# A change to a kernel

A Trainium2 kernel in raw Bass. Each change is traced through the code before it is run; then its result is given, and at the end why.

## The inputs

The reference program's inputs, by name, type and shape:

~~~text
x: float32 [4, 1024, 512]
cond_1024: float32 [4, 512]
mask_BxS_bf1: bool [4, 1024]
L0_cond_torus_dist: float32 [1, 1024, 1024]
L0_cond_ln1_g: float32 [512]
L0_cond_ln1_b: float32 [512]
L0_cond_Wqkv: float32 [512, 1536]
L0_cond_Wout: float32 [512, 512]
L0_cond_torus_scale: float32 [16]
L0_cond_ln2_g: float32 [512]
L0_cond_ln2_b: float32 [512]
L0_cond_W1: float32 [512, 2048]
L0_cond_b1: float32 [2048]
L0_cond_W2: float32 [2048, 512]
L0_cond_b2: float32 [512]
L0_cond_Wt: float32 [512, 1024]
L0_cond_bt: float32 [1024]
L1_cond_g1: float32 [512]
L1_cond_w_ada1: float32 [1024, 512]
L1_cond_b_ada1: float32 [1024]
L1_cond_w_qkv: float32 [1536, 512]
L1_cond_b_qkv: float32 [1536]
L1_cond_w_proj: float32 [512, 512]
L1_cond_b_proj: float32 [512]
L1_cond_g2: float32 [512]
L1_cond_w_ada2: float32 [1024, 512]
L1_cond_b_ada2: float32 [1024]
L1_cond_w_fc1: float32 [2048, 512]
L1_cond_b_fc1: float32 [2048]
L1_cond_w_fc2: float32 [512, 2048]
L1_cond_b_fc2: float32 [512]
~~~

## The kernel

This version passes the check below. Parts that the changes do not touch are left out, as marked.

~~~python
from contextlib import ExitStack
import concourse.bass as bass
from concourse import mybir
F32, F32R, BF16, U8 = mybir.dt.float32, mybir.dt.float32r, mybir.dt.bfloat16, mybir.dt.uint8
ACT, ALU, AX = mybir.ActivationFunctionType, mybir.AluOpType, mybir.AxisListType
P = 128
B, L, D, H, F = 4, 1024, 512, 16, 2048
HD = D // H
T = B * L
DC, FC, LT = D // P, F // P, L // P
BLK = 512
NBLK, TPB = T // BLK, BLK // P
# ... lines 13 to 20 left out
    def up(self, by=1):
        self.n += by
        return self.h, by
# ... lines 24 to 26 left out
    def wait_ge(self, sem, value):
        value += sem.base
        if value > self.seen.get(sem, 0):
            self.e.wait_ge(sem.h, value)
            self.seen[sem] = value
    def settle(self):
        self.wait_ge(self.own, self.own.n - self.own.base)
class Ring:
    def __init__(self, bufs):
        self.bufs, self.n, self.freed, self.at = bufs, 0, [()] * len(bufs), {}
    def take(self, eng, key, *freed):
# ... lines 38 to 42 left out
        self.at[key] = self.bufs[k]
        return self.bufs[k]
class Loads:
    def __init__(self, bufs, sems):
        self.bufs, self.sems, self.n, self.freed, self.at = bufs, sems, 0, [()] * len(bufs), {}
    def take(self, eng, key, n_dma, *freed):
# ... lines 49 to 53 left out
        self.at[key] = self.bufs[k], self.sems[k], self.sems[k].n - self.sems[k].base + 16 * n_dma
        return self.bufs[k], self.sems[k]
    def ready(self, eng, key):
        buf, sem, value = self.at[key]
# ... lines 58 to 63 left out
        k, before = i % len(self.bufs), i // len(self.bufs)
# ... lines 65 to 77 left out
        self.sp = Engine(nc.sync, self.new_sem())
# ... lines 79 to 83 left out
        self.K, self.nc, self.name, self.sems, self.n = K, K.nc, name, [], 0
# ... lines 85 to 112 left out
def stage_qkv0(K):
    nc, a, pe, dve, act, pool, sp = K.nc, K.a, K.pe, K.dve, K.act, K.pool, K.sp
    with Stage(K, "A") as S:
# ... lines 116 to 118 left out
        hT = S.sb("hT", [P, DC, BLK])
        hi = [S.sb(f"hThi{i}", [P, DC, BLK], F32R) for i in range(2)]
        lo = [S.sb(f"hTlo{i}", [P, DC, BLK], F32R) for i in range(2)]
# ... lines 122 to 124 left out
        qst = S.stores("qstage", 4, [P, 2, BLK], F32R, 2)
        vst = S.stores("vstage", 2, [P, D])
        ps_r = S.ps_ring("pA", 7, [P, BLK])
# ... lines 128 to 137 left out
        def load_x(i):
            x, s = xs.take(sp, i, 1, (s_turned, DC * (i + 1)))
            nc.sync.dma_start(x[:], x_rows[i * BLK:(i + 1) * BLK, :].rearrange("(t p) d -> p t d", p=P)).then_inc(*s.up(16))
# ... lines 141 to 143 left out
        def sync_program():
# ... lines 145 to 153 left out
            for i in range(NBLK):
                if i + 2 < NBLK:
                    load_x(i + 2)
                for j in range(2 * DC):
# ... lines 158 to 160 left out
                    for n, part in enumerate(("hi", "lo")):
                        nc.sync.dma_start(K.qk_s[w, part][c * P:(c + 1) * P, i * BLK:(i + 1) * BLK],
                                          buf[:, n, :].bitcast(F32)).then_inc(*s.up(16))
                for t in range(TPB):
                    buf, s = vst.of(TPB * i + t)
                    sp.wait_ge(s_v, TPB * i + t + 1)
                    nc.sync.dma_start(K.v_s[i * BLK + t * P:i * BLK + (t + 1) * P, :], buf[:]).then_inc(*s.up(16))
            qst.done(sp)
            vst.done(sp)
        def turn(i):
            x = xs.at[i][0]
# ... lines 172 to 177 left out
        def tensor_program():
# ... lines 179 to 185 left out
            for i in range(NBLK):
                h, l = hi[i % 2], lo[i % 2]
                pe.wait_ge(s_lo, i + 1)
                for j in range(2 * DC + TPB):
                    if j == 6 and i + 1 < NBLK:
# ... lines 191 to 210 left out
        def w_split_lo(j):
            dve.wait_ge(s_whi, j + 1)
            cols = slice(j * D, (j + 1) * D)
            nc.vector.tensor_tensor(w_lo[:, :, cols], wtmp.at[j][0][:], w_hi[:, :, cols], ALU.subtract).then_inc(*s_wlo.up())
        def modulate(i):
            b = i * BLK // L
            act.wait_ge(s_mod, 1)
            act.wait_ge(s_lo, i)
            for c in range(DC):
                act.wait_ge(s_turned, DC * i + c + 1)
                nc.scalar.activation(hT[:, c, :], ps_r.at["turned", i, c][:], ACT.Identity, bias=K.B0[:, c, b:b + 1],
                                     scale=K.G0[:, c, b:b + 1]).then_inc(*s_hT.up())
        def scalar_program():
# ... lines 224 to 229 left out
            for i in range(NBLK):
                for j in range(2 * DC):
                    if j == 6 and i + 1 < NBLK:
# ... lines 233 to 235 left out
                    nc.scalar.activation(sg[:, 0, :], ps_r.at["mm", i, j][:], ACT.Copy,
                                         scale=-INV_SQRT_HD if j < DC else 1.0).then_inc(*s_qhi.up())
                for t in range(TPB):
                    vg = vst.room(act, TPB * i + t)
                    act.wait_ge(s_mm, (2 * DC + TPB) * i + 2 * DC + t + 1)
                    nc.scalar.activation(vg[:], ps_r.at["mm", i, 2 * DC + t][:], ACT.Copy).then_inc(*s_v.up())
        def stats(i):
# ... lines 243 to 250 left out
            nc.vector.tensor_scalar(v, mv[:, :, 1], 1.0, LN_EPS, ALU.mult, ALU.add).then_inc(*s_var.up())
        def normalise(i):
            x, mv = xs.at[i][0], mean[i % 2]
# ... lines 254 to 259 left out
            nc.vector.tensor_scalar(t_, t_, -0.5, 1.5, ALU.mult, ALU.add).then_inc(*dve.own.up())
# ... lines 261 to 271 left out
        def vector_program():
# ... lines 273 to 279 left out
            nc.vector.tensor_tensor(tp[:], pt[:], btT[:].unsqueeze(2).to_broadcast([P, 2 * DC, B]), ALU.add).then_inc(*dve.own.up())
            dve.settle()
            nc.vector.tensor_scalar(tp[:, 0:DC, :], tp[:, 0:DC, :], 1.0, None, ALU.add).then_inc(*dve.own.up())
# ... lines 283 to 286 left out
            nc.vector.tensor_tensor(K.B0[:], K.B0[:], tp[:, DC:, :], ALU.add).then_inc(*s_mod.up())
            nc.vector.tensor_scalar(K.cpad[:], mkr8[:], -NEG, NEG, ALU.mult, ALU.add).then_inc(*dve.own.up())
# ... lines 289 to 291 left out
            for i in range(NBLK):
                for j in range(2 * DC):
                    sg = qst.bufs[(2 * DC * i + j) % len(qst.bufs)]
                    dve.wait_ge(s_qhi, 2 * DC * i + j + 1)
                    nc.vector.scalar_tensor_tensor(sg[:, 1, :], ps_r.at["mm", i, j][:], -INV_SQRT_HD if j < DC else 1.0, sg[:, 0, :],
                                                   ALU.mult, ALU.subtract).then_inc(*s_qlo.up())
                    if i + 1 < NBLK and j == 1:
                        stats(i + 1)
                    if i + 1 < NBLK and j == 3:
                        normalise(i + 1)
                if i + 1 < NBLK:
                    low_half(i + 1)
        def gpsimd_program():
# ... lines 305 to 311 left out
            for i in range(NBLK):
# ... lines 313 to 329 left out
def stage_attention(K, lay):
    nc, a, pe, dve, act, pool, sp = K.nc, K.a, K.pe, K.dve, K.act, K.pool, K.sp
# ... lines 332 to 335 left out
    with Stage(K, f"T{lay}") as S:
# ... lines 337 to 363 left out
        def load_pair(p):
# ... lines 365 to 370 left out
            for n, (qp, kp) in enumerate((("hi", "hi"), ("hi", "lo"), ("lo", "hi"))):
                rows = slice(n * HD, (n + 1) * HD)
                nc.sync.dma_start(qs[rows, :, :].bitcast(F32), part("q", qp)).then_inc(*s_q.up(16))
                nc.sync.dma_start(ks[rows, :, :].bitcast(F32), part("k", kp)).then_inc(*s_k.up(16))
# ... lines 375 to 401 left out
        def score(s):
# ... lines 403 to 406 left out
            for g in range(L // BLK):
                op = nc.tensor.matmul(ps[:, g * BLK:(g + 1) * BLK], qs[0:rows_s, j, t * P:(t + 1) * P],
                                      ks[0:rows_s, j, g * BLK:(g + 1) * BLK], start=True, stop=True)
# ... lines 410 to 449 left out
        def copy_turned(s, g, engine):
# ... lines 451 to 456 left out
            dst, src = pT[n % 2][:, g * HALF:(g + 1) * HALF, t * P:(t + 1) * P], pt_r.at["turn", s, g][:]
# ... lines 458 to 482 left out
        def minimum(s):
# ... lines 484 to 491 left out
            if bias:
                dve.wait_ge(s_bias, s + 1)
                nc.vector.tensor_tensor_reduce(sn[:], sp_r.at[s][:], bt[s % 2][:], 1.0, 3.4e38, ALU.add, ALU.min, m).then_inc(*s_min.up())
            else:
                nc.vector.tensor_scalar(sn[:], sp_r.at[s][:], 1.0, None, ALU.mult, ALU.min, m).then_inc(*s_min.up())
        def output(n):
# ... lines 498 to 500 left out
            sm, ps = sums[n % 5], pt_r.at["out", n]
            dve.wait_ge(s_rec, n + 1)
            dve.wait_ge(s_ovT, n + 1)
            hc = slice(h % GRP * HD, (h % GRP + 1) * HD)
# ... lines 505 to 541 left out
def rstd_start(K, v, var, scale, eps, s_var):
    K.nc.vector.tensor_scalar(v, var, scale, eps, ALU.mult, ALU.add).then_inc(*s_var.up())
def rstd_pow(K, r, v, s_pow):
    K.nc.gpsimd.tensor_tensor(r, v, K.mhalf[:, 0:1], ALU.pow).then_inc(*s_pow.up())
def rstd_end(K, v, r, t):
# ... lines 547 to 549 left out
    nc.vector.tensor_scalar(t, t, -0.5, 1.5, ALU.mult, ALU.add).then_inc(*dve.own.up())
# ... lines 551 to 554 left out
SHAPE = {"qkv": (D, 3 * D), "proj": (D, D), "fc1": (D, F), "fc2": (F, D), "ada1": (D, 2 * D), "ada2": (D, 2 * D)}
TERN_ORDER = ((4, "ada1"), (5, "ada2"), (0, "qkv"), (1, "proj"), (2, "fc1"), (3, "fc2"))
CH = 2 * D
def pieces(n):
    rows, cols = SHAPE[n]
    wide = CH if cols % CH == 0 else D
    tall = CH // wide
    return [(slice(c * P, (c + tall) * P), slice(n0, n0 + wide), wide)
            for c in range(0, rows // P, tall) for n0 in range(0, cols, wide)]
N_MLP_W = F // 256
def stage_mlp0(K):
    nc, a, pe, dve, act, pool, sp = K.nc, K.a, K.pe, K.dve, K.act, K.pool, K.sp
    outer = ExitStack()
    with outer:
        sb = lambda name, shape, dt=F32: outer.enter_context(nc.sbuf_tensor(name, shape, dt))
        w1h, w1l = sb("w1h", [P, DC, F], F32R), sb("w1l", [P, DC, F], F32R)
        w2h, w2l = sb("w2h", [P, FC, D], F32R), sb("w2l", [P, FC, D], F32R)
# ... lines 572 to 574 left out
def stage_outproj(K, w1h, w1l, w2h, w2l, raw_b):
    nc, a, pe, dve, act, pool, sp = K.nc, K.a, K.pe, K.dve, K.act, K.pool, K.sp
    with Stage(K, "C") as S:
# ... lines 578 to 580 left out
        o_l, x_l = S.loads("oC", 3, [P, D]), S.loads("xC", 5, [P, D])
# ... lines 582 to 591 left out
        s_To, s_oh, s_ol, s_mm, s_x, s_bn, s_ag, s_rs, s_xh, s_Tx, s_hT, s_hi, s_lo, s_xb = (S.sem() for _ in range(14))
        TAIL = 9
        pieces_w = [(a["L0_cond_Wout"][c * P:(c + 2) * P, :], wo_hi[:, c:c + 2, :], wo_lo[:, c:c + 2, :], 2, D) for c in (0, 2)]
        for j in range(N_MLP_W):
            cols = slice(j * 256, (j + 1) * 256)
# ... lines 597 to 606 left out
        def split_lo(j):
            _, hi_w, lo_w, _, n = pieces_w[j]
            dve.wait_ge(s_whi, j + 1)
            nc.vector.tensor_tensor(lo_w, raw.at[j][0][:].rearrange("p (c n) -> p c n", n=n), hi_w, ALU.subtract).then_inc(*s_wlo.up())
# ... lines 611 to 613 left out
        def load_x(i):
            x, s = x_l.take(sp, i, 1, (s_xh, i + 1), (s_xb, i + 1))
            nc.sync.dma_start(x[:], a["x"].rearrange("b l d -> (b l) d")[i * P:(i + 1) * P, :]).then_inc(*s.up(16))
        def sync_program():
# ... lines 618 to 626 left out
            for s in range(NT + TAIL):
# ... lines 628 to 633 left out
                if 0 <= s - 4 < NT:
                    i = s - 4
                    sp.wait_ge(s_xb, i + 1)
                    buf, sem = xb.of(i)
                    nc.sync.dma_start(K.x1_s[i * P:(i + 1) * P, :], buf[:]).then_inc(*sem.up(16))
                if 0 <= s - 7 < NT:
                    i = s - 7
                    rows = slice(i * P, (i + 1) * P)
                    sp.wait_ge(s_lo, i + 1)
                    for buf_r, half in ((hi, "hi"), (lo, "lo")):
                        buf, sem = buf_r.of(i)
                        nc.sync.dma_start(K.h2_s[half][:, rows].rearrange("(c p) t -> p c t", p=P), buf[:].bitcast(F32)).then_inc(*sem.up(16))
# ... lines 646 to 674 left out
        def o_high(i):
# ... lines 676 to 678 left out
            nc.scalar.activation(oh[i % 2][:], po_r.at[i][:].rearrange("p (c t) -> p c t", t=P), ACT.Copy).then_inc(*s_oh.up())
        def affine(i):
# ... lines 681 to 684 left out
            for c in range(DC):
                op = nc.scalar.activation(hT[i % 2][:, c, :], px_r.at[i][:, c * P:(c + 1) * P], ACT.Identity,
# ... lines 687 to 704 left out
        def o_low(i):
# ... lines 706 to 708 left out
            nc.vector.tensor_tensor(ol[i % 2][:], po_r.at[i][:].rearrange("p (c t) -> p c t", t=P), oh[i % 2][:],
# ... lines 710 to 714 left out
        def residual(i):
            x = x_l.ready(dve, i)
            dve.wait_ge(s_mm, i + 1)
            nc.vector.tensor_tensor(x[:], pm_r.at[i][:], x[:], ALU.add).then_inc(*s_x.up())
        def normalise(i):
# ... lines 720 to 723 left out
            nc.vector.tensor_scalar(xh[i % 2][:], x_l.at[i][0][:], t[:, 6:7], t[:, 9:10], ALU.subtract, ALU.mult).then_inc(*s_xh.up())
        def vector_program():
            split_lo(0)
            split_lo(1)
            for s in range(NT + TAIL):
                if 0 <= s - 2 < NT:
                    i = s - 2
                    dve.wait_ge(s_x, i + 1)
                    nc.vector.bn_stats(st[i % 8][:, 0:6], x_l.at[i][0][:]).then_inc(*s_bn.up())
# ... lines 733 to 746 left out
        def inverse_root(i):
# ... lines 748 to 750 left out
            nc.gpsimd.tensor_scalar(v, t[:, 7:8], 1.0, LN_EPS, ALU.mult, ALU.add).then_inc(*pool.own.up())
# ... lines 752 to 756 left out
            nc.gpsimd.tensor_scalar(w, w, -0.5, 1.5, ALU.mult, ALU.add).then_inc(*pool.own.up())
            pool.settle()
            nc.gpsimd.tensor_tensor(r, r, w, ALU.mult).then_inc(*s_rs.up())
        def gpsimd_program():
            pool.wait_ge(s_vec, 48)
            for i in range(NT):
                inverse_root(i)
                buf = xb.room(pool, i)
                nc.gpsimd.tensor_tensor(buf[:], x_l.at[i][0][:], b2b[:], ALU.add).then_inc(*s_xb.up())
# ... lines 766 to 770 left out
def stage_fc0(K, w1h, w1l, w2h, w2l, raw_b):
    nc, a, pe, dve, act, pool, sp = K.nc, K.a, K.pe, K.dve, K.act, K.pool, K.sp
    LAG = 2
    with Stage(K, "M") as S:
        raw = Loads(raw_b, [S.sem() for _ in range(2)])
        b1T = S.sb("b1T", [P, FC])
        hi_l, lo_l = S.loads("mhi", 2, [P, DC, BLK], F32R), S.loads("mlo", 2, [P, DC, BLK], F32R)
        gf = [S.sb(f"gf{i}", [P, BLK]) for i in range(2)]
        gh = [S.sb(f"gh{i}", [P, BLK], F32R) for i in range(3)]
        gl = [S.sb(f"gl{i}", [P, BLK], F32R) for i in range(3)]
        bpb, xb2 = S.sb("bpb", [P, D]), S.sb("xb2", [P, D])
        s_bpb, s_xb, s_xbst = S.sem(), S.sem(), S.sem()
        x_l = S.loads("xM", 4, [P, D])
        tern = S.stores("tern", 2, [P, 2 * D], BF16)
        pf_r = S.ps_ring("pf", 3, [P, BLK])
        pacc = [S.ps(f"pacc{i}", [P, D]) for i in range(4)]
        misc = S.ps("pmisc", [P, D])
        asum, wsc = S.sb("asum", [P, 16]), S.sb("wsc", [P, 1])
        cn2, cm2, cs, ct2 = S.sb("cn2", [64, D]), S.sb("cm", [64, 1]), S.sb("cs", [B, 1]), S.sb("ct", [64, 2])
        cn, cm = cn2[0:B, :], cm2[0:B, :]
        half_rows = [slice(32 * half, 32 * half + B) for half in range(2)]
        cqT = S.sb("cqT", [P, DC, B], BF16)
        s_b1, s_cond, s_em, s_emst = S.sem(), S.sem(), S.sem(), S.sem()
        s_f1, s_gf, s_gh, s_gl, s_f2, s_x2, s_xst = (S.sem() for _ in range(7))
        s_asum, s_tot, s_totr, s_tern, s_raw, s_cn, s_cT, s_cq, s_ada, s_emb, s_embr = (S.sem() for _ in range(11))
        work = []
        for i, n in TERN_ORDER:
            work += [("sum", i, n, c, piece) for c, piece in enumerate(pieces(n))]
            work.append(("mean", i, n, 0, None))
            work += [("tern", i, n, c, piece) for c, piece in enumerate(pieces(n))]
            if n.startswith("ada"):
                work.append(("emb", i, n, 0, None))
        at = {}
        n_raw = n_tern = 0
        for kind, i, n, c, piece in work:
            if kind in ("sum", "tern"):
                at[kind, n, c] = n_raw
                n_raw += 1
            if kind == "tern":
                at["store", n, c] = n_tern
                n_tern += 1
        N_STEP = NBLK * FC
        def load_h2(i):
            cols = slice(i * BLK, (i + 1) * BLK)
            for r, half in ((hi_l, "hi"), (lo_l, "lo")):
                buf, s = r.take(sp, i, 1, (s_f1, FC * (i + 1)))
                nc.sync.dma_start(buf[:].bitcast(F32), K.h2_s[half][:, cols].rearrange("(c p) t -> p c t", p=P)).then_inc(*s.up(16))
        def sync_work(kind, i, n, c, piece):
            if kind == "emb":
                j = i - 4
                sp.wait_ge(s_emb, 2 * j + 2)
                for half, r in enumerate(half_rows):
                    nc.sync.dma_start(K.emb_s[j + 1][:, half, :], cn2[r, :]).then_inc(*s_emst.up(16))
                if j == 0:
                    sp.wait_ge(s_emst, 32)
                    load_ada_bias("L1_cond_b_ada2")
                return
            if kind == "mean":
                return
            rows, cols, wide = piece
            buf, s = raw.take(sp, (kind, n, c), 1, (s_raw, at[kind, n, c] + 1))
            nc.sync.dma_start(buf[:].rearrange("p (c n) -> p c n", n=wide), a[SRC[n]][rows, cols].rearrange("(c p) n -> p c n", p=P)).then_inc(*s.up(16))
        def load_ada_bias(name):
            for half, r in enumerate(half_rows):
                nc.sync.dma_start(cn2[r, :], a[name][half * D:(half + 1) * D].partition_broadcast(B)).then_inc(*s_em.up(16))
        def sync_store(kind, i, n, c, piece):
            if kind != "tern" or n.startswith("ada"):
                return
            rows, cols, wide = piece
            k = at["store", n, c]
            buf, s = tern.of(k)
            sp.wait_ge(s_tern, k + 1)
            nc.sync.dma_start(K.tern_s[n][rows, cols].rearrange("(c p) n -> p c n", p=P),
                              buf[:].rearrange("p (c n) -> p c n", n=wide)).then_inc(*s.up(16))
        def sync_program():
            load_h2(0)
            nc.sync.dma_start(b1T[:], a["L0_cond_b1_cols"]).then_inc(*s_b1.up(16))
            nc.sync.dma_start(bpb[:], a["L1_cond_b_proj"].partition_broadcast(P)).then_inc(*s_bpb.up(16))
            for r in half_rows:
                nc.sync.dma_start(cn2[r, :], a["cond_1024"]).then_inc(*s_cond.up(16))
            sync_work(*work[0])
            for u in range(N_STEP):
                i, f = divmod(u, FC)
                if u == 1:
                    sp.wait_ge(s_cT, 1)
                    load_ada_bias("L1_cond_b_ada1")
                if f == 0 and i > 0:
                    store_x2(i - 1)
                if u + 1 < len(work):
# ... lines 860 to 886 stand in the diff
            ps = pf_r.take(pe, u, (s_gf, u + 1))
            for n, (w, x) in enumerate(((w1h, h), (w1h, l), (w1l, h))):
                for d in range(DC):
                    op = nc.tensor.matmul(ps[:], w[:, d, f * P:(f + 1) * P], x[:, d, :], start=n + d == 0, stop=n == 2 and d == DC - 1)
            op.then_inc(*s_f1.up())
        def fc2(u):
            i, f = divmod(u, FC)
            h, l = gh[u % 3], gl[u % 3]
            pe.wait_ge(s_gl, u + 1)
            for t in range(TPB):
                if f == 0:
                    pe.wait_ge(s_x2, TPB * (i - 1) + t + 1 if i else 0)
                for n, (x, w) in enumerate(((h, w2h), (h, w2l), (l, w2h))):
                    op = nc.tensor.matmul(pacc[t][:], x[:, t * P:(t + 1) * P], w[:, f, :], start=f == 0 and n == 0, stop=f == FC - 1 and n == 2)
                op.then_inc(*s_f2.up())
        def tensor_work(kind, i, n, c, piece):
            if kind == "mean":
                q = [m for _, m in TERN_ORDER].index(n)
                pe.wait_ge(s_asum, sum(len(pieces(m)) for _, m in TERN_ORDER[:q + 1]))
                if q >= 2:
                    pe.wait_ge(s_totr, q)
                    pe.wait_ge(s_embr, 4)
                elif q == 1:
                    pe.wait_ge(s_embr, 2)
                else:
                    pe.wait_ge(s_cq, 1)
                nc.tensor.matmul(misc[:, 0:len(pieces(n))], K.ones[:], asum[:, 0:len(pieces(n))], start=True, stop=True).then_inc(*s_tot.up())
            if kind == "tern" and n.startswith("ada"):
                k = at["store", n, c]
                pe.wait_ge(s_tern, k + 1)
                pe.wait_ge(s_totr, i - 3)
                for half in range(2):
                    op = nc.tensor.matmul(misc[32 * half:32 * half + B, :], cqT[:, c, :], tern.of(k)[0][:, half * D:(half + 1) * D],
                                          start=c == 0, stop=c == DC - 1)
                op.then_inc(*s_ada.up())
        def tensor_program():
            pe.wait_ge(s_cn, 1)
            for c in range(DC):
                op = nc.tensor.matmul(misc[:, c * B:(c + 1) * B], cn[:, c * P:(c + 1) * P], K.ident[0:B, 0:B], start=True, stop=True)
            op.then_inc(*s_cT.up())
            for u in range(N_STEP + LAG):
                if u < N_STEP:
                    fc1(u)
                if u >= LAG:
                    fc2(u - LAG)
                if 1 <= u <= len(work):
                    tensor_work(*work[u - 1])
        def scalar_program():
            act.wait_ge(s_b1, 16)
            for u in range(N_STEP):
                f = u % FC
                act.wait_ge(s_f1, u + 1)
                if u >= 2:
                    act.wait_ge(s_gl, u - 1)
                nc.scalar.activation(gf[u % 2][:], pf_r.at[u][:], ACT.Gelu_apprx_tanh, bias=b1T[:, f:f + 1]).then_inc(*s_gf.up())
                if u >= 3:
                    act.wait_ge(s_f2, TPB * (u - 2))
                act.wait_ge(s_gf, u + 1)
                nc.scalar.activation(gh[u % 3][:], gf[u % 2][:], ACT.Copy).then_inc(*s_gh.up())
        def vector_work(kind, i, n, c, piece):
            q = [m for _, m in TERN_ORDER].index(n)
            if kind == "sum":
                buf = raw.ready(dve, (kind, n, c))
                if c == 0 and q:
                    dve.wait_ge(s_tot, q)
                nc.vector.tensor_reduce(asum[:, c:c + 1], buf[:], AX.X, ALU.add, apply_absolute_value=True).then_inc(*s_asum.up())
                dve.wait_ge(s_asum, s_asum.n - s_asum.base)
                nc.vector.engine_nop().then_inc(*s_raw.up())
            elif kind == "mean":
                rows, cols = SHAPE[n]
                w = K.wmean[:, i:i + 1]
                dve.wait_ge(s_tot, q + 1)
                nc.vector.tensor_reduce(w, misc[:, 0:len(pieces(n))], AX.X, ALU.add).then_inc(*s_totr.up())
                dve.wait_ge(s_totr, q + 1)
                nc.vector.tensor_scalar(w, w, 1.0 / (rows * cols), Q_EPS, ALU.mult, ALU.max).then_inc(*dve.own.up())
                dve.settle()
                nc.vector.reciprocal(wsc[:], w).then_inc(*dve.own.up())
                dve.settle()
            elif kind == "tern":
                buf, k = raw.ready(dve, (kind, n, c)), at["store", n, c]
                nc.vector.tensor_scalar(buf[:], buf[:], wsc[:], ROUND, ALU.mult, ALU.add).then_inc(*dve.own.up())
                dve.settle()
                nc.vector.tensor_scalar(buf[:], buf[:], ROUND, 1.0, ALU.subtract, ALU.min).then_inc(*dve.own.up())
                dve.settle()
                if k >= 2:
                    m, cc = tern_of[k - 2]
                    if m.startswith("ada"):
                        dve.wait_ge(s_ada, k - 1)
                    else:
                        tern_room(k)
                nc.vector.tensor_scalar(tern.of(k)[0][:], buf[:], -1.0, None, ALU.max).then_inc(*s_tern.up())
                dve.wait_ge(s_tern, k + 1)
                nc.vector.engine_nop().then_inc(*s_raw.up())
            else:
                j = i - 4
                dve.wait_ge(s_em, 32 * (j + 1))
                dve.wait_ge(s_ada, DC * (j + 1))
                for r in half_rows:
                    nc.vector.tensor_scalar(ct2[r, j:j + 1], cm2[r, :], K.wmean[r, i:i + 1], 1.0 / 127.0, ALU.mult, ALU.mult).then_inc(*dve.own.up())
                dve.settle()
                for half, r in enumerate(half_rows):
                    nc.vector.scalar_tensor_tensor(cn2[r, :], misc[r, :], ct2[r, j:j + 1], cn2[r, :],
                                                   ALU.mult, ALU.add).then_inc(*s_embr.up())
                    dve.wait_ge(s_embr, 2 * j + half + 1)
                    nc.vector.tensor_scalar(cn2[r, :], cn2[r, :], 1.0 if half == 0 else 0.0, None, ALU.add).then_inc(*s_emb.up())
        tern_of = {k: (n, c) for (kind, n, c), k in at.items() if kind == "store"}
        n_ada = 2 * DC
        def tern_room(k):
# ... lines 995 to 1000 stand in the diff
                nc.vector.tensor_reduce(cm2[r, :], cn2[r, :], AX.X, ALU.max, apply_absolute_value=True).then_inc(*dve.own.up())
            dve.settle()
            for r in half_rows:
                nc.vector.tensor_scalar(cm2[r, :], cm2[r, :], Q_EPS, None, ALU.max).then_inc(*dve.own.up())
            dve.settle()
            nc.vector.reciprocal(cs[:], cm).then_inc(*dve.own.up())
            dve.settle()
            nc.vector.tensor_scalar(cs[:], cs[:], 127.0, None, ALU.mult).then_inc(*dve.own.up())
            dve.settle()
            nc.vector.tensor_scalar(cn, cn, cs[:, 0:1], ROUND, ALU.mult, ALU.add).then_inc(*dve.own.up())
            dve.settle()
            nc.vector.tensor_scalar(cn, cn, ROUND, 127.0, ALU.subtract, ALU.min).then_inc(*s_cn.up())
            dve.wait_ge(s_cT, 1)
            nc.vector.tensor_copy(cqT[:], misc[:, 0:DC * B].rearrange("p (c b) -> p c b", b=B)).then_inc(*s_cq.up())
            for u in range(N_STEP + LAG):
                if u < N_STEP:
                    dve.wait_ge(s_gh, u + 1)
                    if u >= 3:
                        dve.wait_ge(s_f2, TPB * (u - 2))
                    nc.vector.tensor_tensor(gl[u % 3][:], gf[u % 2][:], gh[u % 3][:], ALU.subtract).then_inc(*s_gl.up())
                i, f = divmod(u - LAG, FC)
                if u >= LAG and f == FC - 1:
                    for t in range(TPB):
# ... lines 1024 to 1038 stand in the diff
        vector_program()
def load_ada(K, S, i, s_g, s_b):
    nc, sp = K.nc, K.sp
    G, Sh, gg = S.sb(f"Gada{i}", [P, B, D]), S.sb(f"Sada{i}", [P, B, D]), S.sb(f"gada{i}", [P, D])
    nc.sync.dma_start(gg[:], K.a[f"L1_cond_g{i}"].partition_broadcast(P)).then_inc(*s_g.up(16))
    def load(b):
        nc.sync.dma_start(G[:, b, :], K.emb_s[i][b, 0, :].partition_broadcast(P)).then_inc(*s_b[b].up(16))
        nc.sync.dma_start(Sh[:, b, :], K.emb_s[i][b, 1, :].partition_broadcast(P)).then_inc(*s_b[b].up(16))
    def ready(b, s_G):
        K.pool.wait_ge(s_g, 16)
        K.pool.wait_ge(s_b[b], 32)
        nc.gpsimd.tensor_tensor(G[:, b, :], G[:, b, :], gg[:], ALU.mult).then_inc(*s_G.up())
    return G, Sh, load, ready
def step_of(K, src, step, sc, s_step):
    nc, dve = K.nc, K.dve
    nc.vector.tensor_reduce(step, src, AX.X, ALU.max, apply_absolute_value=True).then_inc(*dve.own.up())
    dve.settle()
    nc.vector.tensor_scalar(step, step, Q_EPS, 1.0 / 127.0, ALU.max, ALU.mult).then_inc(*dve.own.up())
    dve.settle()
    nc.vector.reciprocal(sc, step).then_inc(*s_step.up())
def stage_qkv1(K):
    nc, a, pe, dve, act, pool, sp = K.nc, K.a, K.pe, K.dve, K.act, K.pool, K.sp
    with Stage(K, "D") as S:
        wq = S.sb("wtqkv", [P, DC, 3 * D], BF16)
        bT, bqT, bvb = S.sb("bqkT", [P, 2 * DC]), S.sb("bqT", [P, DC]), S.sb("bvb", [P, D])
        x_l = S.loads("xD", 6, [P, D])
        xn, jk = [S.sb(f"xnD{i}", [P, D]) for i in range(4)], [S.sb(f"jkD{i}", [P, D]) for i in range(3)]
        junk = S.sb("sqD", [P, D])
        xq = [S.sb(f"xqD{i}", [P, D], BF16) for i in range(3)]
        sm = [S.sb(f"smD{i}", [P, 8]) for i in range(8)]
        dg = [S.sb(f"dgD{i}", [P, P]) for i in range(3)]
        xT = [S.sb(f"xTD{i}", [P, DC, BLK], BF16) for i in range(3)]
        tb = [S.sb(f"TbD{i}", [P, 2, BLK]) for i in range(2)]
        dq = [S.sb(f"dqD{i}", [P, TPB]) for i in range(3)]
        tm = [S.sb(f"tmD{i}", [P, BLK]) for i in range(3)]
        qst, vst = S.stores("qstageD", 4, [P, 2, BLK], F32R, 2), S.stores("vstageD", 2, [P, D])
        ps_r, pt_r, pb = S.ps_ring("pD", 4, [P, BLK]), S.ps_ring("ptD", 2, [P, DC * P], BF16), [S.ps(f"pbD{i}", [P, BLK]) for i in range(2)]
        s_w, s_b, s_g, s_sq, s_var, s_pow, s_xn, s_xm, s_step, s_jk, s_xq, s_dq, s_dg = (S.sem() for _ in range(13))
        s_T, s_xT, s_bc, s_tb, s_mm, s_tm, s_qhi, s_qlo, s_v, s_G, s_bq = (S.sem() for _ in range(11))
        s_ada = [S.sem() for _ in range(B)]
        N_GRP = 2 * DC + TPB
        TAIL = 9
        def load_x(i):
            x, s = x_l.take(sp, i, 1, (s_xn, i + 1))
            nc.sync.dma_start(x[:], K.x2_s[i * P:(i + 1) * P, :]).then_inc(*s.up(16))
        nc.sync.dma_start(bT[:], a["L1_cond_b_qkv_cols"][:, 0:2 * DC]).then_inc(*s_b.up(16))
        nc.sync.dma_start(bvb[:], a["L1_cond_b_qkv"][2 * D:3 * D].partition_broadcast(P)).then_inc(*s_b.up(16))
        G, Sh, load_b, ready_b = load_ada(K, S, 1, s_g, s_ada)
        def groups(s):
            i, q = divmod(s - 7, TPB)
            return [(i, j) for j in range(3 * q, 3 * q + 3)] if 0 <= i < NBLK else []
        def sync_program():
            load_x(0)
            load_b(0)
            for i in range(1, 4):
                load_x(i)
            nc.sync.dma_start(wq[:], K.tern_s["qkv"].rearrange("(c p) n -> p c n", p=P)).then_inc(*s_w.up(16))
            for b in range(1, B):
                load_b(b)
            for s in range(NT + TAIL):
                if s + 4 < NT:
                    load_x(s + 4)
                for i, j in groups(s - 1):
                    if j < 2 * DC:
                        w, c = "qk"[j // DC], j % DC
                        buf, sem = qst.of(2 * DC * i + j)
                        sp.wait_ge(s_qlo, 2 * DC * i + j + 1)
                        for n, part in enumerate(("hi", "lo")):
                            nc.sync.dma_start(K.qk_s[w, part][c * P:(c + 1) * P, i * BLK:(i + 1) * BLK],
                                              buf[:, n, :].bitcast(F32)).then_inc(*sem.up(16))
                    else:
                        t = j - 2 * DC
                        buf, sem = vst.of(TPB * i + t)
                        sp.wait_ge(s_v, TPB * i + t + 1)
                        nc.sync.dma_start(K.v_s[i * BLK + t * P:i * BLK + (t + 1) * P, :], buf[:]).then_inc(*sem.up(16))
            qst.done(sp)
            vst.done(sp)
        def turn(i):
            blk, t = divmod(i, TPB)
            ps = pt_r.take(pe, i, (s_xT, i + 1))
# ... lines 1119 to 1144 left out
        def scalar_program():
            for s in range(NT + TAIL):
                if s < NT:
                    x = x_l.ready(act, s)
# ... lines 1149 to 1173 left out
                if 0 <= s - 3 < NT:
# ... lines 1175 to 1179 left out
                    nc.scalar.activation(xT[blk % 3][:, :, t * P:(t + 1) * P], pt_r.at[i][:].rearrange("p (c q) -> p c q", q=P),
                                         ACT.Copy).then_inc(*s_xT.up())
        def vector_program():
            dve.wait_ge(s_b, 32)
            nc.vector.tensor_scalar(bqT[:], bT[:, 0:DC], -INV_SQRT_HD, None, ALU.mult).then_inc(*s_bq.up())
            for s in range(NT + TAIL):
# ... lines 1186 to 1188 left out
                if 0 <= s - 1 < NT:
# ... lines 1190 to 1196 left out
                    nc.vector.scalar_tensor_tensor(xn[i % 4][:], x_l.at[i][0][:], t[:, 2:3], G[:, b, :], ALU.mult, ALU.mult).then_inc(*s_xn.up())
# ... lines 1198 to 1201 left out
                for i, j in groups(s):
                    if j < 2 * DC:
# ... lines 1204 to 1208 left out
                        nc.vector.tensor_tensor(tm[u % 3][:], ps_r.at[i, j][:], tb[i % 2][:, j // DC, :], ALU.mult).then_inc(*s_tm.up())
                    else:
# ... lines 1211 to 1213 left out
                        nc.vector.scalar_tensor_tensor(buf[:], ps_r.at[i, j][:], dq[i % 3][:, t:t + 1], bvb[:], ALU.mult, ALU.add).then_inc(*s_v.up())
                for i, j in groups(s):
                    if j < 2 * DC:
# ... lines 1217 to 1220 left out
                        nc.vector.scalar_tensor_tensor(sg[:, 1, :], tm[u % 3][:], bcol, sg[:, 0, :], ALU.add, ALU.subtract).then_inc(*s_qlo.up())
# ... lines 1222 to 1231 left out
        def gpsimd_program():
            for s in range(NT + TAIL):
# ... lines 1234 to 1238 left out
                if 0 <= s - 1 < NT:
# ... lines 1240 to 1242 left out
                    nc.gpsimd.tensor_tensor(xn[i % 4][:], xn[i % 4][:], Sh[:, b, :], ALU.add).then_inc(*s_xm.up())
# ... lines 1244 to 1255 left out
def stage_mlp1(K):
    nc, a, pe, dve, act, pool, sp = K.nc, K.a, K.pe, K.dve, K.act, K.pool, K.sp
    with Stage(K, "F") as S:
        wp, w1, w2 = S.sb("wtproj", [P, DC, D], BF16), S.sb("wtfc1", [P, DC, F], BF16), S.sb("wtfc2", [P, FC, D], BF16)
        brow, braw, blow = S.sb("browF", [3, F], F32R), S.sb("brawF", [3, F]), S.sb("blowF", [3, F], F32R)
        bf2, winv = S.sb("bf2", [P, D]), S.sb("winv", [P, 1])
        o_l, x_l = S.loads("oF", 3, [P, D]), S.loads("xF", 4, [P, D])
# ... lines 1263 to 1273 left out
        hT = [S.sb(f"hTF{i}", [P, FC, P], BF16) for i in range(2)]
# ... lines 1275 to 1279 left out
        s_so, s_jo, s_oq, s_To, s_oT, s_pp, s_x3, s_sq, s_rs, s_xb, s_G = (S.sem() for _ in range(11))
# ... lines 1281 to 1286 left out
        def load_tile(i):
            rows = slice(i * P, (i + 1) * P)
            o, s = o_l.take(sp, i, 1, (s_jo, i + 1))
            nc.sync.dma_start(o[:], K.o_s[rows, :]).then_inc(*s.up(16))
            x, s = x_l.take(sp, i, 1, (s_x3, i + 1))
            nc.sync.dma_start(x[:], K.x2b_s[rows, :]).then_inc(*s.up(16))
# ... lines 1293 to 1342 left out
        def fc1(i, n):
# ... lines 1344 to 1348 left out
            for g in range(2):
                cols = slice((2 * n + g) * D, (2 * n + g + 1) * D)
# ... lines 1351 to 1361 left out
        def fc2(i, g):
# ... lines 1363 to 1366 left out
            for c in range(8 * g, 8 * g + 8):
                op = nc.tensor.matmul(p2[:], hT[i % 2][:, c, :], w2[:, c, :], start=c == 0, stop=c == FC - 1)
# ... lines 1369 to 1389 left out
        def round_o(i):
# ... lines 1391 to 1393 left out
            nc.scalar.activation(jo[i % 2][:], o_l.at[i][0][:], ACT.Identity, scale=col(i, 1), bias=K.round[:]).then_inc(*s_jo.up())
# ... lines 1395 to 1466 left out
        def residual(i):
            x = x_l.ready(dve, i)
            dve.wait_ge(s_pp, i + 1)
            if i >= 4:
                dve.wait_ge(s_xb, i - 3)
                dve.wait_ge(s_sq, i - 3)
            dve.settle()
            nc.vector.scalar_tensor_tensor(x3[i % 4][:], pp[:], col(i, 2), x[:], ALU.mult, ALU.add).then_inc(*s_x3.up())
# ... lines 1475 to 1481 left out
        def normalise(i):
            dve.wait_ge(s_rs, i + 1)
            dve.wait_ge(s_xg, i + 1)
            nc.vector.scalar_tensor_tensor(xn[i % 3][:], xn[i % 3][:], col(i, 5), Sh[:, i * P // L, :], ALU.mult, ALU.add).then_inc(*dve.own.up())
# ... lines 1486 to 1500 left out
        def output(i):
            dve.wait_ge(s_xb, i + 1)
# ... lines 1503 to 1505 left out
            nc.vector.scalar_tensor_tensor(buf[:], p2[:], col(i, 15), buf[:], ALU.mult, ALU.add).then_inc(*s_y.up())
# ... lines 1507 to 1556 left out
        def inverse_root(i):
            v, r, t = col(i, 4), col(i, 5), col(i, 6)
            pool.wait_ge(s_sq, i + 1)
            nc.gpsimd.tensor_scalar(v, col(i, 3), 1.0 / D, RMS_EPS, ALU.mult, ALU.add).then_inc(*pool.own.up())
# ... lines 1561 to 1565 left out
            nc.gpsimd.tensor_scalar(t, t, -0.5, 1.5, ALU.mult, ALU.add).then_inc(*pool.own.up())
            pool.settle()
            nc.gpsimd.tensor_tensor(r, r, t, ALU.mult).then_inc(*s_rs.up())
        def gpsimd_program():
            for i in range(NT):
# ... lines 1571 to 1576 left out
                nc.gpsimd.tensor_tensor(buf[:], x3[i % 4][:], bf2[:], ALU.add).then_inc(*s_xb.up())
# ... lines 1578 to 1582 left out
def build_program(nc, a, out):
    top = ExitStack()
    with top:
        K = Kernel(nc, top, a, out)
        def scratch(name, shape, dt=F32):
            return nc.dram_tensor(name, shape, dt, kind="Internal").ap()
        K.qk_s = {(w, p): scratch(f"s_{w}{p}", (D, T)) for w in "qk" for p in ("hi", "lo")}
        K.v_s, K.o_s = scratch("s_v", (T, D)), scratch("s_o", (T, D))
        K.x1_s, K.x2_s, K.x2b_s = (scratch("s_" + n, (T, D)) for n in ("x1", "x2", "x2b"))
        K.h2_s = {p: scratch(f"s_h2{p}", (D, T)) for p in ("hi", "lo")}
        K.tern_s = {n: scratch("s_t" + n, SHAPE[n], BF16) for n in ("qkv", "proj", "fc1", "fc2")}
        K.emb_s = {i: scratch(f"s_emb{i}", (B, 2, D)) for i in (1, 2)}
        sb = lambda name, shape, dt=F32: top.enter_context(nc.sbuf_tensor(name, shape, dt))
        K.ident, K.identb, K.ones = sb("ident", [P, P]), sb("identb", [P, P], BF16), sb("ones", [P, P])
        K.G0, K.B0, K.ascale = sb("G0", [P, DC, B]), sb("B0", [P, DC, B]), sb("ascale", [P, H])
        K.cpad, K.mhalf = sb("cpad", [B, L], F32R), sb("mhalf", [P, TPB])
        K.round, K.wmean = sb("round", [P, 1]), sb("wmean", [P, 6])
# ... lines 1600 to 1626 left out
~~~

## The check

Each version is built for the chip and then run in the instruction-level simulator with its race detector on. The run must end, and the outputs must be finite and agree with the reference within bounds. A version can fail by a data race, a semaphore race, a deadlock, NaN or inf, wrong values, a read of memory that it has not written, or a refusal by the build. The simulator fills memory that was never written with NaN and refuses most reads of bytes that still belong to an earlier tile.

## Change 1, to the kernel above

~~~diff
--- before.py
+++ after.py
@@ -860,27 +860,33 @@
                     sync_work(*work[u + 1])
                 if 1 <= u <= len(work):
                     sync_store(*work[u - 1])
-                if f == 4:
+                if i > 0 and 0 <= f - 3 < TPB:
+                    store_x2b(i - 1, f - 3)
+                if f == 4 and i + 1 < NBLK:
+                    load_h2(i + 1)
+                if f == 8:
                     for t in range(TPB):
-                        rows = slice(i * BLK + t * P, i * BLK + (t + 1) * P)
+                        rows = rows_of(i, t)
                         x, s = x_l.take(sp, (i, t), 1, (s_xst, 16 * (TPB * i + t + 1)), (s_xb, TPB * i + t + 1))
                         nc.sync.dma_start(x[:], K.x1_s[rows, :]).then_inc(*s.up(16))
-                    if i + 1 < NBLK:
-                        load_h2(i + 1)
             store_x2(NBLK - 1)
+            for t in range(TPB):
+                store_x2b(NBLK - 1, t)
             sp.wait_ge(s_xst, 16 * NT)
             sp.wait_ge(s_xbst, 16 * NT)
             sp.wait_ge(s_emst, 64)
             tern.done(sp)
+        def rows_of(i, t):
+            return slice(i * BLK + t * P, i * BLK + (t + 1) * P)
         def store_x2(i):
             for t in range(TPB):
-                rows = slice(i * BLK + t * P, i * BLK + (t + 1) * P)
                 sp.wait_ge(s_x2, TPB * i + t + 1)
                 if TPB * i + t:
                     sp.wait_ge(s_xst, 16 * (TPB * i + t))
-                nc.sync.dma_start(K.x2_s[rows, :], x_l.at[i, t][0][:]).then_inc(*s_xst.up(16))
-                sp.wait_ge(s_xb, TPB * i + t + 1)
-                nc.sync.dma_start(K.x2b_s[rows, :], xb2[:]).then_inc(*s_xbst.up(16))
+                nc.sync.dma_start(K.x2_s[rows_of(i, t), :], x_l.at[i, t][0][:]).then_inc(*s_xst.up(16))
+        def store_x2b(i, t):
+            sp.wait_ge(s_xb, TPB * i + t + 1)
+            nc.sync.dma_start(K.x2b_s[rows_of(i, t), :], xb2[:]).then_inc(*s_xbst.up(16))
         def fc1(u):
             i, f = divmod(u, FC)
             h, l = hi_l.ready(pe, i), lo_l.ready(pe, i)
@@ -995,6 +1001,13 @@
             sem = tern.sems[k % 2]
             before = sum(1 for m in range(n_ada, k) if m % 2 == k % 2)
             dve.wait_ge(sem, 16 * before)
+        def with_bias(i, t):
+            k = TPB * i + t
+            dve.wait_ge(s_bpb, 16)
+            dve.wait_ge(s_x2, k + 1)
+            if k:
+                dve.wait_ge(s_xbst, 16 * k)
+            nc.vector.tensor_tensor(xb2[:], x_l.at[i, t][0][:], bpb[:], ALU.add).then_inc(*s_xb.up())
         def vector_program():
             dve.wait_ge(s_cond, 32)
             for r in half_rows:
@@ -1024,15 +1037,12 @@
                         x = x_l.ready(dve, (i, t))
                         dve.wait_ge(s_f2, TPB * (u - LAG) + t + 1)
                         nc.vector.tensor_tensor(x[:], pacc[t][:], x[:], ALU.add).then_inc(*s_x2.up())
-                    dve.wait_ge(s_bpb, 16)
-                    for t in range(TPB):
-                        k = TPB * i + t
-                        dve.wait_ge(s_x2, k + 1)
-                        if k:
-                            dve.wait_ge(s_xbst, 16 * k)
-                        nc.vector.tensor_tensor(xb2[:], x_l.at[i, t][0][:], bpb[:], ALU.add).then_inc(*s_xb.up())
+                if u >= FC + 2 and 0 <= u % FC - 2 < TPB:
+                    with_bias(u // FC - 1, u % FC - 2)
                 if u < len(work):
                     vector_work(*work[u])
+            for t in range(TPB):
+                with_bias(NBLK - 1, t)
         sync_program()
         tensor_program()
         scalar_program()
~~~

### Trace

1. The hunks in order.
 - Hunk 1, SP loop: `store_x2b(i - 1, f - 3)` is added at f = 3..6 for i > 0. `load_h2(i + 1)` stays at f == 4, now alone. The four x loads into `x_l` move from f == 4 to f == 8.
 - Hunk 1, tail and helpers: four `store_x2b(NBLK - 1, t)` follow `store_x2(NBLK - 1)`. `rows_of` is new. `store_x2` loses its `s_xb` wait and its store of `xb2`, and both go to `store_x2b`. Semaphores: `s_xb`, `s_xst`, `s_xbst`.
 - Hunk 2: `with_bias(i, t)` on DVE writes `xb2` from `x_l` and `bpb`, waits on `s_bpb`, `s_x2`, `s_xbst`, and increments `s_xb`.
 - Hunk 3: the loop over four tiles after the residual is removed. `with_bias(u // FC - 1, u % FC - 2)` runs before `vector_work(*work[u])`. Four calls follow the loop.

2. Constants: T = 4096, BLK = 512, so NBLK = 8 and TPB = 4. FC = 16, so N_STEP = 128. LAG = 2, so the DVE loop runs u = 0..129.

3. Coverage of `with_bias`. The condition is `u >= FC + 2 and 0 <= u % FC - 2 < TPB`. First trip: u = 18 gives (0, 0), then 19, 20, 21 give (0, 1..3). Middle: u = 66..69 gives (3, 0..3). Last in the loop: u = 114..117 gives (6, 0..3), while 128 and 129 have remainders 0 and 1. The tail gives (7, 0..3), so k runs 0..31 in order. On SP, i = 1..7 at f = 3..6 gives blocks 0..6 and the tail gives block 7. Both sides make 32 trips in the same order, and `sp.wait_ge(s_xbst, 16 * NT)` with NT = 32 is met in count.

4. Is x finished when `with_bias` reads it? The residual of block 0 is at u - LAG = 15, u = 17, incrementing `s_x2` to 4. `dve.wait_ge(s_x2, k + 1)` orders the read behind the write. `bpb` comes by one DMA with 16, and `dve.wait_ge(s_bpb, 16)` covers it. Both operands are fp32 [128, 512] in SBUF, which DVE may read.

5. Is `xb2` overwritten while its store reads it? `dve.wait_ge(s_xbst, 16 * k)` needs all k earlier stores complete. Store k itself cannot be in flight before `s_xb` reaches k + 1, so increments from a later DMA cannot fill the count. The single buffer is protected, at the price of a strict hand-over between DVE and SP for each tile.

6. Is an x buffer reloaded too early? At f == 8 of block 1 the slots of block 0 are retaken, with `(s_xst, 16 * (TPB * i + t + 1)), (s_xb, TPB * i + t + 1)` registered as their release. The body of `take` is left out, so how it applies them is not visible. By schedule, `with_bias(0, 3)` is at DVE u = 21 and SP reaches f == 8 at u = 24, and the next residual is at u = 33. The distances are in the right direction. `load_h2` keeps its place at f == 4.

7. Now the hand-over of step 5 against everything else on the two queues. DVE at u = 16(i+1) + 2 + t waits for store t - 1, which SP issues at its own step 16(i+1) + 3 + (t - 1), the same u. So for t ≥ 1, DVE step u, ahead of its `vector_work(*work[u])`, needs SP to have got through the start of SP step u. Question: does SP, at step u or before, wait for something that DVE produces at step u or later?

8. SP step u runs `sync_work(*work[u + 1])`. For "sum" and "tern" pieces this takes one of two `raw` slots, released by `s_raw` from a use two raw pieces back, thus work[u - 1] or earlier. `sync_store(*work[u - 1])` waits on `s_tern` from DVE step u - 1. Both lie behind DVE step u, so those two close.

9. The "emb" kind differs. `sync_work` for it has `sp.wait_ge(s_emb, 2 * j + 2)`, and `s_emb` is incremented by `vector_work` of that same item: `nc.vector.tensor_scalar(cn2[r, :], ...).then_inc(*s_emb.up())`. SP meets item u + 1 at step u, while DVE executes it at step u + 1. Here SP step u blocks until DVE step u + 1 has finished. Where are the emb items?

10. `pieces("ada1")`: SHAPE is (512, 1024), CH = 1024, `wide` = 1024, `tall` = 1, so c = 0..3 and one column start: 4 pieces. An ada weight makes 4 sums, 1 mean, 4 terns, 1 emb = 10 items. ada1 takes work[0..9] with emb at 9. ada2 takes work[10..19] with emb at 19, j = 1, waiting for `s_emb` ≥ 4. Each emb item raises `s_emb` by 2, so 4 needs the second one.

11. First emb: SP step 8 waits for DVE step 9. No `with_bias` runs before u = 18, so DVE gets there. This one passes.

12. Second emb: SP step 18 (i = 1, f = 2) calls `sync_work(*work[19])` and waits for `s_emb` ≥ 4. DVE step 18 runs `with_bias(0, 0)` with k = 0, so no `s_xbst` wait, then work[18]. DVE step 19 runs `with_bias(0, 1)` first: k = 1, `dve.wait_ge(s_xbst, 16)`. Only `store_x2b` increments `s_xbst`, and the first call, `store_x2b(0, 0)`, is at SP step 19 (f = 3), after SP step 18. DVE step 19 reaches `vector_work(*work[19])`, which would raise `s_emb` to 4, only after that wait.

13. Can either side slip past? The semaphore wait for a DMA is held on the issuing sequencer, as the Trainium skill's "DMA: Bandwidth & Descriptors" states, so SP issues nothing of step 19 while it stands in step 18. The DVE queue is strict FIFO by the Trainium skill's "PSUM — Partial Sum Buffer", so the wait at k = 1 holds back work[19]. `Engine.wait_ge` drops a wait only if a value at least as large was seen, and neither was. The cycle is SP 18 → DVE 19 → SP 19 → SP 18, independent of timing.

14. How did the earlier order avoid this? All four bias adds sat at DVE u = 17 and the stores at SP u = 16. Those stores precede SP step 18, so no emb wait stood between them. Spreading the stores to f = 3..6 put SP step 18 in the middle.

15. Other places, briefly. PE: `fc1` and `fc2` get no new wait, but `fc2` needs `s_gl` from DVE, so PE and ACT also stop a few steps later. Races before the stop: `with_bias(0, 0)` and the x2 stores of block 0 both only read x, and `xb2` is written once. No unordered pair appears up to there.

16. Weighing. Counts, operands and buffer reuse hold as far as printed lines show. The circular wait at u = 18 and 19 is met on every schedule, with the second emb item at index 19 fixed by shapes. The forecast is a hang, SP on `s_emb` and DVE on `s_xbst`.

Verdict before the run: it deadlocks (chance of passing: 2 in 100).

### Result

The version deadlocked.

~~~text
DeadlockException: Deadlock detected!
simulate(): machine quiescent with 42 timeline(s) still parked — deadlock:
  core 0 I-21401: parked on SemWait { wait: SyncWait { sync_type: semaphore, id: 140, ant_name: Some("s41"), wait_mode: sem_ge_imm, wait_value: Some(4), wait_reg: None }, receive_overhead_ns: 0 }
  core 0 I-22349: parked on SemWait { wait: SyncWait { sync_type: semaphore, id: 127, ant_name: Some("s28"), wait_mode: sem_ge_imm, wait_value: Some(469), wait_reg: None }, receive_overhead_ns: 29 }
~~~

## Why change 1 failed

Another version passed the same check. Against the failing version:

~~~diff
--- before.py
+++ after.py
@@ -856,12 +856,12 @@
                     load_ada_bias("L1_cond_b_ada1")
                 if f == 0 and i > 0:
                     store_x2(i - 1)
+                if i > 0 and 0 <= f - 2 < TPB:
+                    store_x2b(i - 1, f - 2)
                 if u + 1 < len(work):
                     sync_work(*work[u + 1])
                 if 1 <= u <= len(work):
                     sync_store(*work[u - 1])
-                if i > 0 and 0 <= f - 3 < TPB:
-                    store_x2b(i - 1, f - 3)
                 if f == 4 and i + 1 < NBLK:
                     load_h2(i + 1)
                 if f == 8:
~~~

The Sync queue at u = 18 reaches `sync_work(*work[u + 1])`, that is work[19], the second "emb" item. There `sp.wait_ge(s_emb, 2 * j + 2)` with j = 1 asks for 4. The first printed wait, value 4, is likely this one; the message names no variable, and the value 469 cannot be placed from the printed lines.

Only DVE raises `s_emb` to 4, in `vector_work` of work[19] at its u = 19. Ahead of it there runs `with_bias(0, 1)`, where k = 1 and `dve.wait_ge(s_xbst, 16 * k)` asks for 16. That increment comes from `store_x2b(0, 0)`, which SP issues at f - 3 = 0, its u = 19, behind the blocked wait. The cycle is closed.

The passing kernel wrote and stored all four `xb2` tiles through SP u = 16 and DVE u = 17, before the wait for 4.

The repair's `store_x2b(i - 1, f - 2)` stands before `sync_work`, so SP issues store 0 at u = 18, needing only `with_bias(0, 0)` of DVE u = 18. This cures the cycle.

The rule comes from the code and the message. A chip would hang too: the Trainium skill's DMA page holds semaphore waits on the issuing sequencer, and its PSUM page makes the VectorE queue strict FIFO.

The trace in hindsight. The forecast was right, by the real cause. Step 12 decided it, resting on step 10's count: 4 sums, 1 mean, 4 terns and 1 emb make 10 items, which puts the second emb at index 19, met by SP at u = 18 and by DVE at u = 19.

Step 6 rested on the left-out body of `take` and said so; this run, stopped near u = 19, does not settle the x reload at u = 24, though the passing version keeps those lines and ran to its end. Step 13's reading of `Engine.wait_ge` agrees with its printed body. The parked wait for 4 fits the SP side; no printed wait confirms the DVE side at 16.

To carry over. When stores of a single buffer are spread over steps that interleave with another work list, list every wait on the issuing queue between the old and new position, and check that the engine meeting each wait is not held first by those stores.
